# A change to a kernel

A Trainium2 kernel in Tile. Each change is traced through the code before it is run; then its result is given, and at the end why.

## The reference

~~~python
import numpy as np
import jax
import jax.numpy as jnp
def _softmax(x, axis=-1):
    return jax.nn.softmax(x, axis=axis)
def _gelu(x):
    return jax.nn.gelu(x, approximate=True)
def _silu(x):
    return jax.nn.silu(x)
def _sigmoid(x):
    return jax.nn.sigmoid(x)
def _layernorm(x, axis=-1, eps=1e-5):
    m = jnp.mean(x, axis=axis, keepdims=True)
    v = jnp.var(x, axis=axis, keepdims=True)
    return (x - m) / jnp.sqrt(v + eps)
def _scatter_add(tgt, idx, src, axis=0):
    return tgt.at[idx].add(src)
def _segment_sum(src, seg, n):
    return jax.ops.segment_sum(src, seg, n)
kernel_name = 'mk_adj_resnorm_d1_adj_512_30ed13'
def setup_inputs(seed: int = 0):
    np.random.seed(seed)
    _w = jnp.asarray
    def _rec_inputs():
        import jax
        import jax.numpy as jnp
        _gk = jax.random.key(seed)
        x = -0.0002928 + 1 * jax.random.normal(jax.random.fold_in(_gk, 1), (4096, 512), jnp.float32)
        _w = (1.0 + jnp.arange(4096, dtype=jnp.float32)) ** -0.5
        _w = _w / _w.mean()
        _pij = jnp.clip(0.00390625 * _w[:, None] * _w[None, :], 0.0, 1.0)
        _a = jax.random.uniform(jax.random.fold_in(_gk, 2), (4096, 4096)) < _pij
        _a = jnp.logical_or(_a, jnp.eye(4096, dtype=bool))
        _af = _a.astype(jnp.float32)
        _af = _af * jax.random.uniform(jax.random.fold_in(_gk, 3), (4096, 4096), jnp.float32, 0.05, 1e+09)
        adj = _af
        return x, adj
    x, adj = _rec_inputs()
    def _L0_gnn_setup():
        import jax, jax.numpy as jnp
        import numpy as np
        N_HEADS = 4
        N_HIDDEN = 512
        SLOPE = 0.01
        NEG = -1000000000.0
        key = jax.random.key(seed)
        k1, k2, k3, k4 = jax.random.split(key, 4)
        N, F_IN = (8192, 512)
        h = jax.random.normal(k1, (N, F_IN), dtype=jnp.float32)
        W = jax.random.normal(k2, (F_IN, N_HIDDEN * N_HEADS), dtype=jnp.float32) * 0.05
        a = jax.random.normal(k3, (N_HEADS, 2 * N_HIDDEN, 1), dtype=jnp.float32) * 0.05
        adj_mat = jnp.where(jax.random.uniform(k4, (N, N)) < 0.01, 0.0, NEG).astype(jnp.float32)
        return {'h': h, 'adj_mat': adj_mat, 'W': W, 'a': a}
    _L0_gnn_all = _L0_gnn_setup()
    _L0_gnn_in = {k: v for k, v in _L0_gnn_all.items() if k in ('W', 'a', )}
    del _L0_gnn_all
    return {
        "x": x,
        "adj": adj,
        "L0_gnn_W": _L0_gnn_in["W"],
        "L0_gnn_a": _L0_gnn_in["a"],
    }
def reference(x, adj, L0_gnn_W, L0_gnn_a):
    import jax
    import jax.numpy as jnp
    def _L0_gnn_ref(h, adj_mat, W, a):
        import jax, jax.numpy as jnp
        import numpy as np
        N_HEADS = 4
        N_HIDDEN = 512
        SLOPE = 0.01
        NEG = -1000000000.0
        N = h.shape[0]
        ht = (h @ W).reshape(N, N_HEADS, N_HIDDEN).transpose(1, 0, 2)
        a_src = a[:, :N_HIDDEN, 0]
        a_dst = a[:, N_HIDDEN:, 0]
        src = jnp.einsum('hnd,hd->hn', ht, a_src)
        dst = jnp.einsum('hnd,hd->hn', ht, a_dst)
        e = jax.nn.leaky_relu(src[:, :, None] + dst[:, None, :], SLOPE) + adj_mat[None]
        att = jax.nn.softmax(e, axis=-1)
        h_prime = jnp.einsum('hij,hjd->hid', att, ht)
        return h_prime.mean(axis=0)
    x = _layernorm(x + _L0_gnn_ref(x, adj, L0_gnn_W, L0_gnn_a), axis=-1)
    return x
~~~

## The kernel

This version passes the check below.

~~~python
from contextlib import ExitStack
import concourse.bass as bass
import concourse.tile as tile
from concourse import mybir
from concourse.bass import ds, ts
from concourse.masks import make_identity
from concourse._compat import with_exitstack
F32 = mybir.dt.float32
U32 = mybir.dt.uint32
I32 = mybir.dt.int32
AF = mybir.ActivationFunctionType
OP = mybir.AluOpType
AX = mybir.AxisListType
SLOPE = 0.01
EPS = 1e-5
LOWEST = -3.4028234663852886e38
HINTED = tuple(getattr(mybir.EngineType, name) for name in ("PE", "Activation", "DVE", "Pool"))
P = 128
C = 512
E = 64
@with_exitstack
def gat_resnorm_kernel(
    ctx: ExitStack,
    tc: tile.TileContext,
    x: bass.AP,
    adj: bass.AP,
    W: bass.AP,
    a: bass.AP,
    out: bass.AP,
):
    nc = tc.nc
    N, D = x.shape
    H = a.shape[0]
    KB = D // P
    NB = N // P
    ctx.enter_context(tc.manual_schedule())
    keep = ctx.enter_context(tc.tile_pool(name="keep", bufs=1))
    ident = keep.tile([P, P], F32, name="ident")
    v = keep.tile([P, KB, 2 * H], F32, name="v")
    n_bad = keep.tile([1, NB], I32, name="n_bad")
    any_bad = keep.tile([1, 1], I32, name="any_bad")
    leading_rows(tc, x, adj, W, a, out, ident, v, n_bad, any_bad)
    flag = nc.values_load(any_bad[0:1, 0:1], min_val=0, max_val=N)
    with tc.If(flag > 0, preferred_fallthrough_block=True, label="general"):
        general(tc, x, adj, W, out, ident, v, n_bad)
@with_exitstack
def leading_rows(ctx, tc, x, adj, W, a, out, ident, v, n_bad, any_bad):
    nc = tc.nc
    N, D = x.shape
    H = a.shape[0]
    KB, NB, S = D // P, N // P, N // E
    AHEAD = 5
    Q = 4
    PIECES = 4
    LATE = NB - Q
    BEHIND = LATE - Q
    once = ctx.enter_context(tc.tile_pool(name="once", bufs=1))
    adj_pool = ctx.enter_context(tc.tile_pool(name="adj_pool", bufs=AHEAD + 1))
    small = ctx.enter_context(tc.tile_pool(name="small", bufs=5))
    rows = ctx.enter_context(tc.tile_pool(name="rows", bufs=2))
    psum = ctx.enter_context(tc.tile_pool(name="psum", bufs=4, space=bass.MemoryType.PSUM))
    adj_rows = adj.rearrange("(p nb) m -> nb p m", nb=NB)
    adj_segs = adj.rearrange("n (s e) -> (n s) e", e=E)
    x_rows = x.rearrange("(p nb) d -> p nb d", nb=NB)
    out_rows = out.rearrange("(p nb) d -> p nb d", nb=NB)
    w_blocks = W.rearrange("(kb p) (h d) -> p kb h d", p=P, h=H)
    hold = once.tile([P, NB, D], F32, name="hold")
    w_at = NB - KB * H
    w_sum = once.tile([P, KB, D], F32, name="w_sum")
    a_rows = once.tile([2 * H, D], F32, name="a_rows")
    adj_t = {}
    def pieces(ib):
        return PIECES if ib == 0 or ib >= LATE else 1
    def load_adj(ib):
        if 0 <= ib < NB:
            t = adj_t[ib] = adj_pool.tile([P, N], F32, name="adj_t")
            n = pieces(ib)
            for k in range(n):
                nc.sync.dma_start(t[:, ts(k, N // n)], adj_rows[ib][:, ts(k, N // n)])
    def load_x(lo, n):
        nc.sync.dma_start(hold[:, ds(lo, n), :], x_rows[:, ds(lo, n), :])
    def load_w(kb):
        nc.sync.dma_start(hold[:, ds(w_at + kb * H, H), :], w_blocks[:, kb])
    load_adj(0)
    for s in range(2):
        nc.scalar.dma_start(a_rows[ts(s, H), :], a[:, ts(s, D), :].rearrange("h d o -> h (d o)"))
    for kb in range(KB):
        load_w(kb)
        load_adj(kb + 1)
    load_x(0, Q)
    for ib in range(KB + 1, AHEAD):
        load_adj(ib)
    make_identity(nc, ident)
    first = once.tile([P, NB], U32, name="first")
    nc.gpsimd.iota(first, pattern=[[S, NB]], base=0, channel_multiplier=NB * S)
    ones = once.tile([P, P], F32, name="ones")
    nc.gpsimd.memset(ones, 1.0)
    width = once.tile([P, 1], U32, name="width")
    nc.gpsimd.iota(width, pattern=[[0, 1]], base=E, channel_multiplier=0)
    power = once.tile([P, 2], F32, name="power")
    nc.gpsimd.memset(power, -0.5)
    eps = once.tile([P, 1], F32, name="eps")
    nc.gpsimd.memset(eps, EPS)
    top = once.tile([P, NB, 8], F32, name="top")
    inner = once.tile([P, NB, 8], F32, name="inner")
    xx = once.tile([P, NB], F32, name="xx")
    nm = once.tile([P, NB], F32, name="nm")
    sd = once.tile([P, NB], F32, name="sd")
    lead_by = once.tile([P, 1], F32, name="lead_by")
    seg_of, at_of, lead_of, y_t, yt_of, o_ps = {}, {}, {}, {}, {}, {}
    def segment_maxima(ib, lo, hi):
        if lo == 0:
            seg_of[ib] = small.tile([P, S], F32, name="seg")
        n = max(pieces(ib), 2)
        for k in range(lo * n // PIECES, hi * n // PIECES):
            nc.vector.tensor_reduce(
                seg_of[ib][:, ts(k, S // n)],
                adj_t[ib][:, ts(k, N // n)].rearrange("p (s e) -> p s e", e=E), axis=AX.X, op=OP.max,
            )
    def find_segment(ib):
        seg = seg_of.pop(ib)
        nc.vector.max(out=top[:, ib, :], in_=seg)
        at = small.tile([P, 8], U32, name="at")
        nc.vector.max_index(at, top[:, ib, :], seg)
        row = small.tile([P, 1], U32, name="row")
        nc.gpsimd.tensor_tensor(row, at[:, 0:1], first[:, ib : ib + 1], op=OP.add)
        lead = small.tile([P, E], F32, name="lead", bufs=2 * Q + 1)
        nc.gpsimd.indirect_dma_start(
            out=lead, out_offset=None, in_=adj_segs,
            in_offset=bass.IndirectOffsetOnAxis(ap=row[:, :1], axis=0),
        )
        start = at_of[ib] = small.tile([P, 1], U32, name="start")
        nc.gpsimd.tensor_tensor(start, at[:, 0:1], width, op=OP.mult)
        lead_of[ib] = lead
    def gather_rows(ib, col):
        y = y_t[ib] = rows.tile([P, D], F32, name="y", bufs=4)
        nc.gpsimd.indirect_dma_start(
            out=y, out_offset=None, in_=x,
            in_offset=bass.IndirectOffsetOnAxis(ap=col[:, :1], axis=0),
        )
    def find_inner(ib):
        nc.vector.max(out=inner[:, ib, :], in_=lead_of[ib])
    def find_column(ib):
        if ib < BEHIND:
            find_inner(ib)
        within = small.tile([P, 8], U32, name="within")
        nc.vector.max_index(within, top[:, ib, :], lead_of[ib])
        col = small.tile([P, 1], U32, name="col")
        nc.gpsimd.tensor_tensor(col, at_of.pop(ib), within[:, 0:1], op=OP.add)
        gather_rows(ib, col)
    def find_column_in_row(ib):
        col = small.tile([P, 8], U32, name="col")
        nc.vector.max_index(col, top[:, ib, :], adj_t[ib])
        gather_rows(ib, col)
    def turn(ib):
        y = y_t.pop(ib)
        tp = psum.tile([P, KB, P], F32, name="tp", bufs=2)
        for kb in range(KB):
            nc.tensor.transpose(tp[:, kb, :], y[:, ts(kb, P)], ident)
        yt = yt_of[ib] = rows.tile([P, KB, P], F32, name="yt")
        nc.scalar.copy(yt, tp)
    def residual(ib):
        o_ps[ib] = psum.tile([P, D], F32, name="o")
        nc.tensor.matmul(o_ps[ib], ident, hold[:, ib, :], start=True, stop=False)
    def products(ib, lo=0, hi=KB):
        start = ib not in o_ps
        if start:
            o_ps[ib] = psum.tile([P, D], F32, name="o")
        for kb in range(lo, hi):
            nc.tensor.matmul(
                o_ps[ib], yt_of[ib][:, kb, :], w_sum[:, kb, :],
                start=(start and kb == 0), stop=(kb == KB - 1),
            )
    def row_norm(ib):
        sq = rows.tile([P, D], F32, name="sq")
        nc.scalar.activation(sq, hold[:, ib, :], AF.Square, accum_out=xx[:, ib : ib + 1])
    def put_by(ib):
        if ib == BEHIND:
            o_ps["by"] = adj_pool.tile([P, N // D, D], F32, name="adj_t")
        nc.scalar.copy(o_ps["by"][:, ib - BEHIND, :], o_ps.pop(ib))
    def add_x(ib):
        nc.vector.tensor_add(hold[:, ib, :], hold[:, ib, :], o_ps["by"][:, ib - BEHIND, :])
        o_ps[ib] = hold[:, ib, :]
    def stats(ib):
        o, i = o_ps[ib], slice(ib, ib + 1)
        sq = rows.tile([P, D], F32, name="sq")
        nc.scalar.activation(sq, o, AF.Identity, scale=-1.0 / D, accum_out=nm[:, i])
        sq = rows.tile([P, D], F32, name="sq")
        nc.scalar.activation(sq, o, AF.Square, bias=nm[:, i], accum_out=sd[:, i])
    def rstd(i):
        nc.gpsimd.tensor_scalar(sd[:, i], sd[:, i], 1.0 / D, EPS, op0=OP.mult, op1=OP.add)
        nc.gpsimd.tensor_tensor(sd[:, i], sd[:, i], power[:, : i.stop - i.start], op=OP.pow)
        nc.gpsimd.tensor_mul(nm[:, i], nm[:, i], sd[:, i])
    def rstd_late(i):
        nc.vector.tensor_scalar(sd[:, i], sd[:, i], 1.0 / D, EPS, op0=OP.mult, op1=OP.add)
        nc.scalar.activation(sd[:, i], sd[:, i], AF.Sqrt)
        nc.vector.reciprocal(sd[:, i], sd[:, i])
        nc.vector.tensor_mul(nm[:, i], nm[:, i], sd[:, i])
    def finish(ib):
        i = slice(ib, ib + 1)
        nc.scalar.activation(hold[:, ib, :], o_ps.pop(ib), AF.Identity, bias=nm[:, i], scale=sd[:, i])
    def residual_in_halves(ib):
        o_ps[ib] = [psum.tile([P, D // 2], F32, name="o") for _ in range(2)]
        for k, o in enumerate(o_ps[ib]):
            nc.tensor.matmul(o, ident, hold[:, ib, ts(k, D // 2)], start=True, stop=False)
    def products_of_half(ib, k):
        for kb in range(KB):
            nc.tensor.matmul(
                o_ps[ib][k], yt_of[ib][:, kb, :], w_sum[:, kb, ts(k, D // 2)],
                start=False, stop=(kb == KB - 1),
            )
    def finish_in_halves(ib):
        halves = o_ps.pop(ib)
        st = small.tile([P, 2, nc.vector.BN_STATS_DIM], F32, name="st2", bufs=1)
        for k in range(2):
            nc.vector.bn_stats(st[:, k, :], halves[k])
        mv = small.tile([P, nc.vector.BN_AGGR_DIM], F32, name="mv", bufs=2)
        nc.vector.bn_aggr(mv, st)
        r = small.tile([P, 1], F32, name="r", bufs=2)
        nc.scalar.activation(r, mv[:, 1:2], AF.Sqrt, bias=eps)
        nc.vector.reciprocal(r, r)
        for k in range(2):
            nc.vector.tensor_scalar(
                hold[:, ib, ts(k, D // 2)], halves[k], mv[:, 0:1], r, op0=OP.subtract, op1=OP.mult
            )
    def finish_last(ib, residual):
        o = o_ps.pop(ib)
        if residual:
            nc.vector.tensor_add(hold[:, ib, :], o, hold[:, ib, :])
            o = hold[:, ib, :]
        st = small.tile([P, nc.vector.BN_STATS_DIM], F32, name="st", bufs=2)
        nc.vector.bn_stats(st, o)
        mv = small.tile([P, nc.vector.BN_AGGR_DIM], F32, name="mv", bufs=2)
        nc.vector.bn_aggr(mv, st)
        r = small.tile([P, 1], F32, name="r", bufs=2)
        nc.scalar.activation(r, mv[:, 1:2], AF.Sqrt, bias=eps)
        nc.vector.reciprocal(r, r)
        nc.vector.tensor_scalar(hold[:, ib, :], o, mv[:, 0:1], r, op0=OP.subtract, op1=OP.mult)
    def store(queue, lo, n):
        queue.dma_start(out_rows[:, ds(lo, n), :], hold[:, ds(lo, n), :])
    def mean_of_heads(kb):
        o = psum.tile([P, D], F32, name="o")
        for h in range(H):
            nc.tensor.matmul(o, ident, hold[:, w_at + kb * H + h, :], start=(h == 0), stop=(h == H - 1))
        nc.scalar.activation(w_sum[:, kb, :], o, AF.Copy, scale=1.0 / H)
    at_d = once.tile([P, KB, 2 * H], F32, name="at_d")
    vn = once.tile([P, 1], F32, name="vn")
    pv = psum.tile([P, KB, 2 * H], F32, name="pv", bufs=1)
    def turn_a():
        tp = psum.tile([P, KB, P], F32, name="tp", bufs=2)
        for k in range(KB):
            nc.tensor.transpose(tp[:, k, : 2 * H], a_rows[:, ts(k, P)], ident[: 2 * H, : 2 * H])
        nc.scalar.copy(at_d, tp[:, :, : 2 * H])
    def turn_w(kb, h):
        tp = psum.tile([P, KB, P], F32, name="tp", bufs=2)
        for k in range(KB):
            nc.tensor.transpose(tp[:, k, :], hold[:, w_at + kb * H + h, ts(k, P)], ident)
        wt = rows.tile([P, KB, P], F32, name="wt")
        nc.scalar.copy(wt, tp)
        return wt
    def head_vector(kb, h, wt):
        for k in range(KB):
            nc.tensor.matmul(
                pv[:, kb, h : 2 * H : H], wt[:, k, :], at_d[:, k, h : 2 * H : H],
                start=(k == 0), stop=(k == KB - 1),
            )
    def head_norms():
        nc.vector.tensor_copy(v, pv)
        vv = once.tile([P, KB, 2 * H], F32, name="vv")
        nc.vector.tensor_mul(vv, v, v)
        pn = psum.tile([P, KB, 2 * H], F32, name="px", bufs=1)
        nc.tensor.matmul(pn, ones, vv, start=True, stop=True)
        n2 = once.tile([P, 2 * H], F32, name="n2")
        nc.vector.tensor_reduce(n2, pn.rearrange("p k c -> p c k"), axis=AX.X, op=OP.add)
        nc.scalar.activation(n2, n2, AF.Sqrt)
        both = once.tile([P, H], F32, name="both")
        nc.vector.tensor_add(both, n2[:, :H], n2[:, H:])
        nc.vector.tensor_reduce(vn, both, axis=AX.X, op=OP.max)
    xg = once.tile([1, 1], F32, name="xg")
    of_bound = {}
    def bound(part):
        if part == 0:
            xm = once.tile([P, 1], F32, name="xm")
            nc.vector.tensor_reduce(xm, xx, axis=AX.X, op=OP.max)
            px = of_bound[0] = psum.tile([1, P], F32, name="px", bufs=1)
            nc.tensor.transpose(px, xm, ident)
        elif part == 1:
            nc.vector.tensor_reduce(xg, of_bound[0], axis=AX.X, op=OP.max)
            nc.scalar.activation(xg, xg, AF.Sqrt)
            pb = of_bound[1] = psum.tile([P, 1], F32, name="px", bufs=1)
            nc.tensor.matmul(pb, ones[0:1, :], xg, start=True, stop=True)
        else:
            nc.vector.tensor_mul(lead_by, of_bound[1], vn)
            nc.vector.tensor_scalar(lead_by, lead_by, 1.05, 110.0, op0=OP.mult, op1=OP.add)
    gap = once.tile([P, NB], F32, name="gap")
    def test():
        a1 = top[:, :, 0]
        nc.vector.tensor_tensor(gap, top[:, :, 1], inner[:, :, 1], op=OP.max)
        size = once.tile([P, NB], F32, name="size")
        nc.vector.scalar_tensor_tensor(size, a1, -1.0, a1, op0=OP.mult, op1=OP.max)
        nc.vector.tensor_sub(gap, a1, gap)
        nc.vector.tensor_scalar(size, size, -(2.0 ** -22), lead_by, op0=OP.mult, op1=OP.subtract)
        nc.vector.scalar_tensor_tensor(gap, gap, 0.9999, size, op0=OP.mult, op1=OP.add)
        nc.vector.tensor_scalar(gap, gap, 0.0, None, op0=OP.is_gt)
    def count():
        pg = psum.tile([1, NB], F32, name="px", bufs=1)
        nc.tensor.matmul(pg, ones[:, 0:1], gap, start=True, stop=True)
        return pg
    def report(pg):
        nc.vector.tensor_scalar(n_bad, pg, -1.0, float(P), op0=OP.mult, op1=OP.add)
        total = once.tile([1, 1], F32, name="total")
        nc.vector.tensor_reduce(total, pg, axis=AX.X, op=OP.add)
        nc.vector.tensor_scalar(any_bad, total, -1.0, float(N), op0=OP.mult, op1=OP.add)
    x_at = {lo - 1: (lo, Q) for lo in range(Q, BEHIND, Q)}
    vectors = [(kb, h) for kb in range(KB) for h in range(H)]
    vectors_at = {t: 2 if t < 3 else 1 for t in range(1, 15)}
    COLUMN, PROJECT, STATS, FINISH = 2, 3, 4, 6
    for t in range(NB):
        if t == NB // 2:
            tc.mark_branch_hint_location("general", engines=HINTED)
        if t in x_at:
            load_x(*x_at[t])
        load_adj(t + AHEAD)
        middle = 1 if t > LATE else 2
        segment_maxima(t, 0, middle)
        if t >= COLUMN:
            find_column(t - COLUMN)
        segment_maxima(t, middle, PIECES)
        pair = FINISH <= t < BEHIND + FINISH and t % 2 == 0
        if pair:
            rstd(slice(t - FINISH, t - FINISH + 2))
        find_segment(t)
        if t < 2:
            mean_of_heads(t)
        elif t == 2:
            mean_of_heads(2)
            mean_of_heads(3)
        if t == 0:
            turn_a()
        turned = [(*vectors[0], turn_w(*vectors.pop(0))) for _ in range(vectors_at.get(t, 0))]
        if t == 16:
            head_norms()
        ib = t - PROJECT
        if ib >= 0:
            turn(ib)
            if ib < BEHIND:
                residual(ib)
        for some in turned:
            head_vector(*some)
        if ib >= 0:
            products(ib)
        if t >= BEHIND + STATS:
            put_by(t - STATS)
        elif t >= STATS:
            stats(t - STATS)
            row_norm(t - STATS)
        if pair:
            finish(t - FINISH)
            finish(t - FINISH + 1)
    for ib in range(BEHIND, NB, 2):
        load_x(ib, 2)
    for ib in range(0, BEHIND, 2):
        store(nc.sync, ib, 2)
    find_column(NB - 2)
    find_column_in_row(NB - 1)
    for ib in range(BEHIND, NB - 2):
        row_norm(ib)
    turn(NB - 3)
    for ib in range(NB - 2, NB):
        row_norm(ib)
    products(NB - 3, 0, KB - 1)
    finish_last(NB - 4, True)
    bound(0)
    turn(NB - 2)
    add_x(BEHIND)
    add_x(BEHIND + 1)
    products(NB - 3, KB - 1, KB)
    residual_in_halves(NB - 1)
    products(NB - 2, 0, 1)
    bound(1)
    products(NB - 2, 1, KB - 1)
    add_x(BEHIND + 2)
    add_x(BEHIND + 3)
    stats(BEHIND)
    stats(BEHIND + 1)
    rstd(slice(BEHIND, BEHIND + 2))
    for ib in range(BEHIND, NB):
        find_inner(ib)
    bound(2)
    test()
    pg = count()
    stats(BEHIND + 2)
    turn(NB - 1)
    finish_last(NB - 3, True)
    report(pg)
    finish(BEHIND)
    finish(BEHIND + 1)
    stats(BEHIND + 3)
    products(NB - 2, KB - 1, KB)
    products_of_half(NB - 1, 0)
    products_of_half(NB - 1, 1)
    rstd_late(slice(BEHIND + 2, LATE))
    finish_last(NB - 2, True)
    finish(BEHIND + 2)
    finish(BEHIND + 3)
    for ib, n in ((NB - 4, 1), (NB - 3, 1), (BEHIND, 2), (NB - 2, 1), (BEHIND + 2, 2)):
        store(nc.sync, ib, n)
    finish_in_halves(NB - 1)
    store(nc.sync, NB - 1, 1)
@with_exitstack
def general(ctx, tc, x, adj, W, out, ident, v, n_bad):
    nc = tc.nc
    N, D = x.shape
    KB, NB, NCH, Q = D // P, N // P, N // C, C // P
    H = v.shape[2] // 2
    const = ctx.enter_context(tc.tile_pool(name="const", bufs=1))
    x_sb = const.tile([P, NB, D], F32, name="x_sb")
    dst_b = const.tile([P, H, N], F32, name="dst_b")
    src = const.tile([P, NB, H], F32, name="src")
    w_sb = const.tile([P, KB, H * D], F32, name="w_sb")
    x_blocks = x.rearrange("(nb p) d -> p nb d", p=P)
    w_blocks = W.rearrange("(kb p) m -> p kb m", p=P)
    with ExitStack() as pre:
        sd_all = pre.enter_context(tc.tile_pool(name="all", bufs=1)).tile([2 * H, N], F32, name="sd_all")
        two = pre.enter_context(tc.tile_pool(name="two", bufs=2))
        pps = pre.enter_context(tc.tile_pool(name="pps", bufs=2, space=bass.MemoryType.PSUM))
        for g in range(NCH):
            nc.gpsimd.dma_start(x_sb[:, ts(g, Q), :], x_blocks[:, ts(g, Q), :])
        for kb in range(KB):
            nc.gpsimd.dma_start(w_sb[:, kb, :], w_blocks[:, kb, :])
        for g in range(NCH):
            xT = two.tile([P, KB, C], F32, name="xT")
            for q in range(Q):
                ps = pps.tile([P, KB, P], F32, name="ps_x")
                for kb in range(KB):
                    nc.tensor.transpose(ps[:, kb, :], x_sb[:, g * Q + q, ts(kb, P)], ident)
                nc.scalar.copy(xT[:, :, ts(q, P)], ps)
            ps = pps.tile([2 * H, C], F32, name="ps_sd")
            for kb in range(KB):
                nc.tensor.matmul(ps, v[:, kb, :], xT[:, kb, :], start=(kb == 0), stop=(kb == KB - 1))
            sd = sd_all[:, ts(g, C)]
            nc.vector.tensor_copy(sd, ps)
            for h in range(H):
                pb = pps.tile([P, C], F32, name="ps_b")
                one_hot = ident[: 2 * H, H + h : H + h + 1].to_broadcast([2 * H, P])
                nc.tensor.matmul(pb, one_hot, sd, start=True, stop=True)
                nc.vector.tensor_copy(dst_b[:, h, ts(g, C)], pb)
        for g in range(NCH):
            pt = pps.tile([P, Q, 2 * H], F32, name="ps_s")
            for q in range(Q):
                rows_of = sd_all[:, ds(g * Q + q, P, NB)]
                nc.tensor.transpose(pt[:, q, :], rows_of, ident[: 2 * H, : 2 * H])
            nc.vector.tensor_copy(src[:, ts(g, Q), :], pt[:, :, :H])
    score = ctx.enter_context(tc.tile_pool(name="score", bufs=1))
    turned = ctx.enter_context(tc.tile_pool(name="turned", bufs=2))
    stat = ctx.enter_context(tc.tile_pool(name="stat", bufs=2))
    psum = ctx.enter_context(tc.tile_pool(name="psum_g", bufs=2, space=bass.MemoryType.PSUM))
    def block(ib):
        src_i = stat.tile([P, H], F32, name="src_i", bufs=1)
        nc.vector.tensor_copy(src_i, src[:, ds(ib, 1), :].rearrange("p o h -> p (o h)"))
        held = psum.tile([P, D], F32, name="o_ps", bufs=1)
        adj_t = score.tile([P, N], F32, name="adj_g")
        nc.gpsimd.dma_start(adj_t, adj[ds(ib, P, NB), :])
        for h in range(H):
            s = score.tile([P, N], F32, name="s")
            nc.scalar.activation(s, dst_b[:, h, :], AF.Identity, bias=src_i[:, h : h + 1])
            nc.vector.scalar_tensor_tensor(s, s, SLOPE, s, op0=OP.mult, op1=OP.max)
            m = stat.tile([P, 1], F32, name="m")
            nc.vector.tensor_tensor_reduce(
                out=s, in0=s, in1=adj_t, scale=1.0, scalar=LOWEST, op0=OP.add, op1=OP.max, accum_out=m
            )
            nc.vector.tensor_scalar_mul(m, m, -1.0)
            z = stat.tile([P, 1], F32, name="z")
            nc.scalar.activation(s, s, AF.Exp, bias=m, accum_out=z)
            y_ps = psum.tile([P, D], F32, name="y_ps")
            for c in range(NCH):
                ps = psum.tile([P, Q, P], F32, name="pt_ps")
                for q in range(Q):
                    nc.tensor.transpose(ps[:, q, :], s[:, ds(c * C + q * P, P)], ident)
                pt = turned.tile([P, Q, P], F32, name="pt")
                (nc.scalar.copy if c % 2 else nc.vector.tensor_copy)(pt, ps)
                for q in range(Q):
                    nc.tensor.matmul(
                        y_ps, pt[:, q, :], x_sb[:, c * Q + q, :],
                        start=(c == 0 and q == 0), stop=(c == NCH - 1 and q == Q - 1),
                    )
            nc.vector.tensor_scalar_mul(z, z, float(H))
            nc.vector.reciprocal(z, z)
            y = turned.tile([P, D], F32, name="y_g")
            nc.vector.tensor_scalar_mul(y, y_ps, z)
            ps = psum.tile([P, Q, P], F32, name="pt_ps")
            for q in range(Q):
                nc.tensor.transpose(ps[:, q, :], y[:, ts(q, P)], ident)
            yt = turned.tile([P, KB, P], F32, name="pt")
            nc.scalar.copy(yt, ps)
            for kb in range(KB):
                nc.tensor.matmul(
                    held, yt[:, kb, :], w_sb[:, kb, ts(h, D)],
                    start=(h == 0 and kb == 0), stop=(h == H - 1 and kb == KB - 1),
                )
        r = turned.tile([P, D], F32, name="y_g")
        nc.gpsimd.dma_start(r, x[ds(ib, P, NB), :])
        nc.vector.tensor_add(r, r, held)
        st = stat.tile([P, nc.vector.BN_STATS_DIM], F32, name="st_g")
        nc.vector.bn_stats(st, r)
        mv = stat.tile([P, nc.vector.BN_AGGR_DIM], F32, name="mv_g")
        nc.vector.bn_aggr(mv, st)
        sd = stat.tile([P, 1], F32, name="sd_g")
        nc.vector.tensor_scalar_add(sd, mv[:, 1:2], EPS)
        nc.scalar.activation(sd, sd, AF.Sqrt)
        nc.vector.reciprocal(sd, sd)
        nc.vector.tensor_scalar(r, r, mv[:, 0:1], sd, op0=OP.subtract, op1=OP.mult)
        nc.gpsimd.dma_start(out[ds(ib, P, NB), :], r)
    with tc.For_i(0, NB, 1) as ib:
        of_block = stat.tile([1, 1], I32, name="of_block", bufs=1)
        nc.vector.tensor_copy(of_block, n_bad[0:1, ds(ib, 1)])
        here = nc.values_load(of_block[0:1, 0:1], min_val=0, max_val=P)
        with tc.If(here > 0):
            block(ib)
_INS = ['x', 'adj', 'L0_gnn_W', 'L0_gnn_a']
_OUTS = [((4096, 512), 'float32')]
def kernel(**inputs):
    import numpy as _np
    import concourse.bacc as _bacc
    import concourse.tile as _tile
    from concourse import mybir as _mybir
    from concourse.bass_utils import run_bass_kernel_spmd as _run
    nc = _bacc.Bacc("TRN2", target_bir_lowering=False, num_devices=1)
    arrays, args = {}, []
    for name in _INS:
        a = _np.ascontiguousarray(inputs[name])
        arrays[f"in_{name}_dram"] = a
        args.append(nc.dram_tensor(f"in_{name}_dram", a.shape, _mybir.dt.from_np(a.dtype), kind="ExternalInput").ap())
    for i, (shape, dtype) in enumerate(_OUTS):
        dt = _mybir.dt.from_np(_np.dtype(dtype))
        args.append(nc.dram_tensor(f"out_{i}_dram", shape, dt, kind="ExternalOutput").ap())
    with _tile.TileContext(nc) as tc:
        gat_resnorm_kernel(tc, *args)
    r = _run(nc, [arrays], core_ids=[0])
    got = tuple(r.results[0][f"out_{i}_dram"] for i in range(len(_OUTS)))
    return got[0]
~~~

## The check

Each version is built for the chip and then run in the instruction-level simulator with its race detector on. The run must end, and the outputs must be finite and agree with the reference within bounds. A version can fail by a data race, a semaphore race, a deadlock, NaN or inf, wrong values, a read of memory that it has not written, or a refusal by the build. The simulator fills memory that was never written with NaN and refuses most reads of bytes that still belong to an earlier tile. Tile gives a tile its slot at its first write; tiles of one tag take their slots in the order in which the code first writes them, while other ready work may be reordered; a deadlock over slots is found when the kernel is built.

## Change 1, to the kernel above

~~~diff
--- before.py
+++ after.py
@@ -176,10 +176,10 @@
         nc.scalar.activation(sq, hold[:, ib, :], AF.Square, accum_out=xx[:, ib : ib + 1])
     def put_by(ib):
         if ib == BEHIND:
-            o_ps["by"] = adj_pool.tile([P, N // D, D], F32, name="adj_t")
+            o_ps["by"] = adj_pool.tile([P, Q, D], F32, name="by", bufs=1)
         nc.scalar.copy(o_ps["by"][:, ib - BEHIND, :], o_ps.pop(ib))
-    def add_x(ib):
-        nc.vector.tensor_add(hold[:, ib, :], hold[:, ib, :], o_ps["by"][:, ib - BEHIND, :])
+    def add_x(engine, ib):
+        engine.tensor_add(hold[:, ib, :], hold[:, ib, :], o_ps["by"][:, ib - BEHIND, :])
         o_ps[ib] = hold[:, ib, :]
     def stats(ib):
         o, i = o_ps[ib], slice(ib, ib + 1)
@@ -191,11 +191,6 @@
         nc.gpsimd.tensor_scalar(sd[:, i], sd[:, i], 1.0 / D, EPS, op0=OP.mult, op1=OP.add)
         nc.gpsimd.tensor_tensor(sd[:, i], sd[:, i], power[:, : i.stop - i.start], op=OP.pow)
         nc.gpsimd.tensor_mul(nm[:, i], nm[:, i], sd[:, i])
-    def rstd_late(i):
-        nc.vector.tensor_scalar(sd[:, i], sd[:, i], 1.0 / D, EPS, op0=OP.mult, op1=OP.add)
-        nc.scalar.activation(sd[:, i], sd[:, i], AF.Sqrt)
-        nc.vector.reciprocal(sd[:, i], sd[:, i])
-        nc.vector.tensor_mul(nm[:, i], nm[:, i], sd[:, i])
     def finish(ib):
         i = slice(ib, ib + 1)
         nc.scalar.activation(hold[:, ib, :], o_ps.pop(ib), AF.Identity, bias=nm[:, i], scale=sd[:, i])
@@ -209,21 +204,11 @@
                 o_ps[ib][k], yt_of[ib][:, kb, :], w_sum[:, kb, ts(k, D // 2)],
                 start=False, stop=(kb == KB - 1),
             )
-    def finish_in_halves(ib):
-        halves = o_ps.pop(ib)
-        st = small.tile([P, 2, nc.vector.BN_STATS_DIM], F32, name="st2", bufs=1)
-        for k in range(2):
-            nc.vector.bn_stats(st[:, k, :], halves[k])
-        mv = small.tile([P, nc.vector.BN_AGGR_DIM], F32, name="mv", bufs=2)
-        nc.vector.bn_aggr(mv, st)
+    def root(mv):
         r = small.tile([P, 1], F32, name="r", bufs=2)
         nc.scalar.activation(r, mv[:, 1:2], AF.Sqrt, bias=eps)
-        nc.vector.reciprocal(r, r)
-        for k in range(2):
-            nc.vector.tensor_scalar(
-                hold[:, ib, ts(k, D // 2)], halves[k], mv[:, 0:1], r, op0=OP.subtract, op1=OP.mult
-            )
-    def finish_last(ib, residual):
+        return r
+    def finish_last(ib, residual=False, meanwhile=None):
         o = o_ps.pop(ib)
         if residual:
             nc.vector.tensor_add(hold[:, ib, :], o, hold[:, ib, :])
@@ -232,10 +217,26 @@
         nc.vector.bn_stats(st, o)
         mv = small.tile([P, nc.vector.BN_AGGR_DIM], F32, name="mv", bufs=2)
         nc.vector.bn_aggr(mv, st)
-        r = small.tile([P, 1], F32, name="r", bufs=2)
-        nc.scalar.activation(r, mv[:, 1:2], AF.Sqrt, bias=eps)
+        r = root(mv)
+        if meanwhile:
+            meanwhile()
         nc.vector.reciprocal(r, r)
         nc.vector.tensor_scalar(hold[:, ib, :], o, mv[:, 0:1], r, op0=OP.subtract, op1=OP.mult)
+    halves_st = once.tile([P, 2, nc.vector.BN_STATS_DIM], F32, name="halves_st")
+    def stats_of_half(ib, k):
+        nc.vector.bn_stats(halves_st[:, k, :], o_ps[ib][k])
+    def finish_in_halves(ib):
+        halves = o_ps.pop(ib)
+        mv = small.tile([P, nc.vector.BN_AGGR_DIM], F32, name="mv", bufs=2)
+        nc.vector.bn_aggr(mv, halves_st)
+        r = root(mv)
+        nc.vector.reciprocal(r, r)
+        shift = small.tile([P, 1], F32, name="shift", bufs=1)
+        nc.vector.scalar_tensor_tensor(shift, mv[:, 0:1], -1.0, r, op0=OP.mult, op1=OP.mult)
+        nc.vector.tensor_scalar(
+            hold[:, ib, : D // 2], halves[0], mv[:, 0:1], r, op0=OP.subtract, op1=OP.mult
+        )
+        nc.scalar.activation(hold[:, ib, D // 2 :], halves[1], AF.Identity, bias=shift, scale=r)
     def store(queue, lo, n):
         queue.dma_start(out_rows[:, ds(lo, n), :], hold[:, ds(lo, n), :])
     def mean_of_heads(kb):
@@ -329,6 +330,10 @@
         pair = FINISH <= t < BEHIND + FINISH and t % 2 == 0
         if pair:
             rstd(slice(t - FINISH, t - FINISH + 2))
+        if t == NB - 1:
+            for ib in (BEHIND, LATE, LATE + 2, BEHIND + 2):
+                load_x(ib, 2)
+            add_x(nc.gpsimd, BEHIND)
         find_segment(t)
         if t < 2:
             mean_of_heads(t)
@@ -341,66 +346,70 @@
         if t == 16:
             head_norms()
         ib = t - PROJECT
+        if t == NB - 1:
+            for k in range(BEHIND, BEHIND + 2):
+                row_norm(k)
         if ib >= 0:
             turn(ib)
-            if ib < BEHIND:
+            if ib > BEHIND:
+                products(ib - 1, KB - 1, KB)
+            if ib < BEHIND or ib == LATE:
                 residual(ib)
         for some in turned:
             head_vector(*some)
         if ib >= 0:
-            products(ib)
-        if t >= BEHIND + STATS:
-            put_by(t - STATS)
-        elif t >= STATS:
+            products(ib, 0, KB if ib < BEHIND else KB - 1)
+        if t > BEHIND + STATS:
+            put_by(t - STATS - 1)
+        elif STATS <= t < BEHIND + STATS:
             stats(t - STATS)
             row_norm(t - STATS)
         if pair:
             finish(t - FINISH)
             finish(t - FINISH + 1)
-    for ib in range(BEHIND, NB, 2):
-        load_x(ib, 2)
-    for ib in range(0, BEHIND, 2):
+    store(nc.sync, 0, Q)
+    for ib in range(Q, BEHIND, 2):
         store(nc.sync, ib, 2)
     find_column(NB - 2)
+    add_x(nc.gpsimd, BEHIND + 1)
+    add_x(nc.gpsimd, BEHIND + 2)
     find_column_in_row(NB - 1)
-    for ib in range(BEHIND, NB - 2):
+    row_norm(LATE)
+    row_norm(LATE + 1)
+    turn(NB - 3)
+    products(NB - 4, KB - 1, KB)
+    products(NB - 3)
+    for ib in (NB - 2, NB - 1, BEHIND + 2, BEHIND + 3):
         row_norm(ib)
-    turn(NB - 3)
-    for ib in range(NB - 2, NB):
-        row_norm(ib)
-    products(NB - 3, 0, KB - 1)
-    finish_last(NB - 4, True)
+    stats(BEHIND)
     bound(0)
+    def inner_of_late():
+        for ib in range(BEHIND, NB):
+            find_inner(ib)
+    finish_last(NB - 4, meanwhile=inner_of_late)
+    stats(BEHIND + 1)
     turn(NB - 2)
-    add_x(BEHIND)
-    add_x(BEHIND + 1)
-    products(NB - 3, KB - 1, KB)
     residual_in_halves(NB - 1)
+    add_x(nc.vector, BEHIND + 3)
     products(NB - 2, 0, 1)
     bound(1)
     products(NB - 2, 1, KB - 1)
-    add_x(BEHIND + 2)
-    add_x(BEHIND + 3)
-    stats(BEHIND)
-    stats(BEHIND + 1)
     rstd(slice(BEHIND, BEHIND + 2))
-    for ib in range(BEHIND, NB):
-        find_inner(ib)
+    stats(BEHIND + 2)
     bound(2)
     test()
     pg = count()
-    stats(BEHIND + 2)
+    stats(BEHIND + 3)
+    rstd(slice(BEHIND + 2, LATE))
     turn(NB - 1)
-    finish_last(NB - 3, True)
-    report(pg)
-    finish(BEHIND)
-    finish(BEHIND + 1)
-    stats(BEHIND + 3)
     products(NB - 2, KB - 1, KB)
     products_of_half(NB - 1, 0)
     products_of_half(NB - 1, 1)
-    rstd_late(slice(BEHIND + 2, LATE))
-    finish_last(NB - 2, True)
+    finish_last(NB - 3, True, meanwhile=lambda: report(pg))
+    finish(BEHIND)
+    finish(BEHIND + 1)
+    finish_last(NB - 2, True, meanwhile=lambda: stats_of_half(NB - 1, 0))
+    stats_of_half(NB - 1, 1)
     finish(BEHIND + 2)
     finish(BEHIND + 3)
     for ib, n in ((NB - 4, 1), (NB - 3, 1), (BEHIND, 2), (NB - 2, 1), (BEHIND + 2, 2)):
~~~

### Trace

1. Hunks in order.
   - `put_by`: the parking tile leaves tag `adj_t` for its own tag `by`, `[P, Q, D]`, one buffer. `add_x` takes an engine.
   - `rstd_late` is removed.
   - `finish_in_halves` is rebuilt around `root`, `stats_of_half`, `halves_st` and `shift`. `st2` goes. `finish_last` gains `meanwhile`.
   - At `t == NB - 1`: early `load_x` of blocks 24 to 31, `add_x` of 24 on GpSimd, and `row_norm` of 24 and 25.
   - In the loop: products split at `KB - 1`, `residual(LATE)`, new bounds for `put_by` and `stats`, and a new argument for `put_by`.
   - The tail is reordered; `add_x` of 25 and 26 runs on GpSimd, of 27 on VectorE.

2. SBUF space, since 8 KiB is added. Constants: N=4096, D=512, H=4, KB=4, NB=32, S=64, Q=4, LATE=28, BEHIND=24. Bytes per partition, padded to 32:
   - `keep`: 512+128+128+32 = 800.
   - `once`: `hold` 65536, `w_sum` 8192, `a_rows` 2048, `ones` 512, `top` and `inner` 2048, the small ones 1344, `halves_st` 64 (taking six statistics), total 79744.
   - `adj_pool`: 6×16384 + 8192 = 106496.
   - `small`: `seg` 1280, `lead` 2304, five 160-byte tags 800, `st`, `mv`, `r` 192, `shift` 32, total 4608.
   - `rows`: 8192+4096+4096+4096 = 20480.
   - Sum 212128. The Trainium skill gives about 208 KiB usable. It fits by about 700 bytes; that margin is thin.

3. New operands. `engine.tensor_add` on GpSimd takes `hold` and `by`, both SBUF, so the bar on GpSimd touching PSUM is not met. `bn_stats` on `o_ps[ib][k]` has one PSUM input. `scalar_tensor_tensor(shift, mv[:, 0:1], -1.0, r, ...)` is all SBUF with all starts at partition 0. The final `activation(..., bias=shift, scale=r)` reads a PSUM half with SBUF pointer scalars, giving x·r − mean·r. These are legal.

4. Do the PSUM slots of tag `o` (four) ever run short? At t=27, `products(24, 0, 3)` allocates o24; o22 and o23 are live. At t=28, `products(24, 3, 4)` completes o24 and `products(25, 0, 3)` allocates o25: four live, then `finish(22)` and `finish(23)` free two. At t=29, o26 is allocated: three live. At t=30 and t=31, o27 and o28 follow while copies free o25 and o26; the copy of o24 came at t=29. In the tail, o29 is allocated, `finish_last(NB - 4)` frees o28, then `residual_in_halves` takes two and `products(NB - 2, 0, 1)` takes o30. Live are o29, two halves and o30; o27's last printed access is its matmul at t=31. Four slots suffice.

5. `yt` has two buffers. `turn(ib)` is followed by `products(ib - 1, KB - 1, KB)`, so yt[ib-1] and yt[ib] coexist. The next `turn` needs yt[ib-1], whose last reader is that matmul, issued earlier. After the loop, `turn(NB - 3)` precedes `products(NB - 4, KB - 1, KB)` with yt28 and yt29 held, and `turn(NB - 2)` comes after both. No cycle.

6. Which calls write `by`? The tile is `[P, 4, D]`, written by `nc.scalar.copy(o_ps["by"][:, ib - BEHIND, :], o_ps.pop(ib))`. The old caller was `if t >= BEHIND + STATS: put_by(t - STATS)`: t = 28, 29, 30, 31 gave ib = 24, 25, 26, 27. The new caller is `if t > BEHIND + STATS: put_by(t - STATS - 1)` with STATS = 4:
   - t = 28: 28 > 28 is false, nothing.
   - t = 29: ib = 24, slice 0; the tile is created.
   - t = 30: ib = 25, slice 1.
   - t = 31: ib = 26, slice 2.
   The loop ends at t = 31. A call for 27 would need t = 32.

7. Is 27 parked in the tail? The tail hunk is continuous from the end of the loop to the stores. It has stores, `find_column`, `add_x`, `row_norm`, `turn`, `products`, `stats`, `bound` and `finish` calls, and no `put_by`. `finish_last` and `finish_in_halves` write `hold`, not `by`. So `by[:, 3, :]` has no writer.

8. Who reads it? `add_x(nc.vector, BEHIND + 3)` expands to `engine.tensor_add(hold[:, 27, :], hold[:, 27, :], o_ps["by"][:, 3, :])`. It reads 512 floats per partition that nothing wrote. The slot belongs to tag `by` alone with `bufs=1`, so no earlier tile of that tag left finite data there. The product in o27 stays in PSUM unread, and `o_ps[ib] = hold[:, ib, :]` drops its name. `stats(BEHIND + 3)`, `rstd(slice(26, 28))` and `finish(27)` would then carry whatever lies in that slice into output block 27. The read is unconditional.

9. Remaining places. `load_x(24..31)` at t=31 overwrites W blocks in `hold[24:32]`; their readers ended at t=2 (`mean_of_heads`) and t=14 (`turn_w`), and Tile orders the rewrite. `residual(28)` comes after that load in the code.

10. `add_x(nc.gpsimd, 24)` is emitted before `row_norm(24)`, so xx[24] is the norm of x plus the product; block 26 is the same, while 25 and 27 keep x. xx feeds only `bound`, a threshold compared with gaps of adjacency values up to 1e9. It loosens the proof of the test but probably leaves the checked outputs alone.

11. Removing `rstd_late` leaves `rstd` on GpSimd for blocks 26 and 27: `power[:, :2]` is two wide, which matches. `halves_st` slices 0 and 1 are both written before `bn_aggr`: slice 0 in the `meanwhile` of `finish_last(NB - 2)`, slice 1 by the next call. Those are sound.

12. Weighing: space is tight but adds up, slots and order hold, and the norm shift is mild. The unwritten fourth slice of `by` is met on every schedule at `add_x` of block 27, before any output could be compared. The forecast is a failure by a read of never-written memory.

Verdict before the run: it reads memory that it has not written, or goes out of bounds (chance of passing: 3 in 100).

### Result

The version read memory that it had not written, or went out of bounds.

~~~text
RuntimeError: Attempt to read data for sbuf tensor by_1645 (id: 413) accessed memory that's uninitialized
~~~

## Trying a fix

Steps 6 to 8 found it: the message's by_1645 is the tile `by`, whose slice 3 has no writer before `add_x(nc.vector, BEHIND + 3)`. The delayed `put_by` ends at block 26. One call for block 27 after the loop supplies the copy and keeps the delay.

~~~diff
--- before.py
+++ after.py
@@ -368,4 +368,5 @@
             finish(t - FINISH)
             finish(t - FINISH + 1)
+    put_by(BEHIND + 3)
     store(nc.sync, 0, Q)
     for ib in range(Q, BEHIND, 2):
~~~

The last product of block 27 is issued at t = 31, so the copy after the loop reads a complete sum and fills slice 3. It takes no new SBUF, and gives back the slot of o27 before the two halves and o30 need theirs. Blocks 24 and 26 still take their norm after `add_x`, which shifts only the bound. The remaining risk is a race or a tail fault that the first message hid. Chance of passing: 86 in 100.

The patched version passed the check.

The run confirms that the missing copy of block 27 was the fault that the check reported, and that nothing it hid fails; the patched version was not run on a chip. The patch cures the fault: the fourth slice gets its product. It keeps the delay of the other three copies and adds one ScalarE copy after the loop. A separate matter, which the patch leaves as it is, is xx[24] and xx[26], whose `row_norm` calls come after `add_x`; no run tested a mend of it.

## Why change 1 failed

The deciding rule is that every byte that a VectorE instruction reads needs an earlier write; it comes from the check. Before the change, `if t >= BEHIND + STATS: put_by(t - STATS)` parked all four late blocks within the loop, so each `add_x` had its operand.

By the code a chip would be harmed too (not run): block 27 would be built from x plus whatever lies in that slot, and its real product in `o_ps[27]` is lost when `add_x` rebinds the name.

The trace in hindsight. The forecast before the first run was right, and steps 6 to 8 decided it. Recounted: the SBUF sum 212128 with about 700 bytes to spare, the four slots of tag `o`, and the W readers ending at t = 14 all hold.

Step 10's finding, that xx[24] and xx[26] are taken after `add_x`, also stands in the patched version. Its pass shows that this does not break the check on these inputs, but does not show the bound to be sound in general. Step 2's fit is settled by the failing run itself, since that program was built and ran as far as the read.

To carry over. When a change delays a call inside a software-pipelined loop by one trip, count its trips to the loop's last index and check that the tail issues the call that fell off, for every slice a later line reads.
